# A change to a kernel

A Trainium2 kernel in raw Bass. Each change is traced through the code before it is run; then its result is given, and at the end why.

## The inputs

From the reference program:

~~~python
kernel_name = 'mk_xattn_ffn_d4_seqx_r8_e36f10'
~~~

The reference program's inputs, by name, type and shape:

~~~text
x: float32 [4, 256, 512]
ctx_4096: float32 [4, 64, 512]
L0_xattn_Wq: float32 [1536, 512]
L0_xattn_Wk: float32 [384, 512]
L0_xattn_Wv: float32 [384, 512]
L0_xattn_Wo: float32 [512, 1536]
L0_ffn_w_gate: float32 [1376, 512]
L0_ffn_w_up: float32 [1376, 512]
L0_ffn_w_down: float32 [512, 1376]
L1_ffn_A_w: float32 [512, 512]
L1_ffn_B_w: float32 [512, 512]
L1_ffn_Wq_w: float32 [16, 512]
L1_ffn_keys: float32 [64, 16]
L2_xattn_Wq: float32 [512, 512]
L2_xattn_bq: float32 [512]
L2_xattn_Wk: float32 [512, 512]
L2_xattn_bk: float32 [512]
L2_ffn_gate_w: float32 [513, 3]
L2_ffn_gate_b: float32 [3]
L2_ffn_w1: float32 [3, 512, 512]
L2_ffn_b1: float32 [3, 512]
L2_ffn_w2: float32 [3, 512, 512]
L2_ffn_b2: float32 [3, 512]
L3_xattn_wq: float32 [512, 512]
L3_xattn_wk: float32 [128, 512]
L3_xattn_wv: float32 [128, 512]
L3_xattn_wo: float32 [512, 512]
L3_xattn_ln_w: float32 [512]
L3_ffn_w1: float32 [1376, 512]
L3_ffn_w2: float32 [1376, 512]
L3_ffn_w3: float32 [512, 1376]
~~~

## The kernel

This version passes the check below. Parts that the changes do not touch are left out, as marked.

~~~python
import concourse.bass as bass
from concourse import mybir
from contextlib import ExitStack
import numpy as np
FP32 = mybir.dt.float32
F32R = mybir.dt.float32r
INT32 = mybir.dt.int32
ALU = mybir.AluOpType
ACT = mybir.ActivationFunctionType
AX = mybir.AxisListType
P = 128
B, S, D = 4, 256, 512
CTX = 64
TOK = B * S
TILES = TOK // P
KT = D // P
HALF = TOK // 2
TPH = TILES // 2
# ... lines 19 to 23 left out
F = 1376
FT = (F + P - 1) // P
NE, RANK, TOPK = 64, 8, 16
ROUT = 16
VISION = int(S * 0.3)
MOE = 3
# ... lines 30 to 47 left out
NSLOT = 5
SPLIT_GAP, SPLIT_LEAD = 5.0, 12.0
# ... lines 50 to 54 left out
    for _ in range(count):
# ... lines 56 to 68 left out
    for pairs, sign, compare in ((RISING, 1, ALU.is_gt), (FALLING, -1, ALU.is_le)):
# ... lines 70 to 76 left out
STAIRS = staircase()
# ... lines 78 to 82 left out
def schedule(only=None):
    steps = []
# ... lines 85 to 89 left out
    for n in range(len(units) + PV_LAG):
# ... lines 91 to 100 left out
        if n < len(units):
# ... lines 102 to 112 left out
            if (s, j) == (0, 3):
                steps.append(("stats", 0, 1))
            if (s, j) == (1, 2):
                steps.append(("turn", 0, 1))
            if (s, j) == (G0, 6):
                steps.append(("stats", 1, 0))
            if (s, j) == (G0 + 1, 6):
                steps.append(("turn", 1, 0))
    steps += [("o0", last_stage, i) for i in range(TPH)] + [("stats", 1, 1)]
    if only == 1:
        return steps
    half_f = (FT + 1) // 2
    steps += [("up0", 0, 0), ("turn", 1, 1), ("up0", 0, 1)]
    steps += [("up0", f, hf) for f in range(1, half_f) for hf in range(2)]
    steps += [("down0", 0, t) for t in range(TILES)] + [("router1",)]
    steps += [("up0", f, hf) for f in range(half_f, FT) for hf in range(2)]
    steps += [("down0", 1, t) for t in range(TPH)] + [("stats", 2, 0)]
# ... lines 130 to 165 stand in the diff
        if e == MOE - 1:
            steps.append(("stats", 6, 0))
        steps += [("out2", e, t) for t in range(TPH, TILES)]
        if e + 2 < MOE:
            steps += [("hid2", e + 2, c, hf) for c in range(KT) for hf in range(2)]
    if only != 6:
        steps += [("k3", c) for c in range(KT)] + [("v3", b) for b in range(B)]
    steps += [("turn", 6, 0), ("stats", 6, 1)]
    if only == 6:
        return steps
    steps += [("q3", 0, 0), ("turn", 6, 1)] + [("q3", c, 0) for c in range(1, KT)] + [("q3", c, 1) for c in range(KT)]
    units = [(b, c) for b in range(B) for c in range(KT)]
    steps.append(("keys3", 0, *units[0]))
    for n in range(len(units) + TURN3_LAG + 1):
# ... lines 180 to 189 left out
        if n > TURN3_LAG:
# ... lines 191 to 193 left out
            if (b, c) == (BPH, TPB - 1):
                steps.append(("stats", 7, 0))
            if (b, c) == (BPH, KT - 1):
                steps.append(("turn", 7, 0))
        if n + 1 < len(units):
            steps.append(("keys3", n + 1, *units[n + 1]))
    steps += [("o3", TILES - 2), ("o3", TILES - 1), ("stats", 7, 1)]
    if only == 7:
        return steps
    steps += [("up3", 0, 0), ("turn", 7, 1), ("up3", 0, 1)]
# ... lines 204 to 231 left out
def spread_splits(base, earliest, first_use):
# ... lines 233 to 244 left out
    for i in range(count):
        after = times[at] + SPLIT_GAP if at >= 0 and i > NSLOT else 0
# ... lines 247 to 259 left out
class Signals:
# ... lines 261 to 270 left out
    def mark(self, name, key, by=1):
        shared = SHARED.get(name, name)
        self.count[shared] = self.count.get(shared, 0) + by
        self.at[name, key] = self.count[shared]
        return self.sem(name), by
    def when(self, name, key):
        return self.sem(name), self.known.at[name, key] if self.known else 1
    def next_bank(self, key, *freed_by):
        n = self.bank % NF_BANK
        self.bank += 1
        ended = self.user.get(n, ())
# ... lines 282 to 286 left out
def build(nc, a, out, known, only=None):
    ctx = ExitStack()
    with ctx:
        sig = Signals(nc, ctx, known)
        def sb(name, shape, dt, scope=ctx):
            return scope.enter_context(nc.sbuf_tensor(name, shape, dt))
        x = sb("x", [P, TILES, D], FP32)
        xn = sb("xn", [P, TPH, D], FP32)
        xT = sb("xT", [P, 2, KT, TOK], F32R)
        ctxT = sb("ctxT", [P, 2, KT, B * CTX], F32R)
# ... lines 297 to 303 left out
        mx = sb("mx", [P, 4, 2 * HPC], FP32)
        sm = sb("sm", [P, 4, 2 * HPC], FP32)
        gwf = sb("gwf", [P, KT, 4], FP32)
        gw = sb("gw", [P, 2, KT, 4], F32R)
        gwr = sb("gwr", [P, 4], FP32)
        gbr = sb("gbr", [P, 4], FP32)
        nfs = ExitStack()
        nf_w = sb("nf_w", [P, 2, D], FP32, nfs)
        nf_a = sb("nf_a", [P, 2, D], FP32, nfs)
        nf_r = sb("nf_r", [P, D], FP32, nfs)
        l = ExitStack()
        nf_m = sb("nf_m", [P, 3, 88], FP32, l)
# ... lines 316 to 320 left out
        q0 = sb("q0", [HD0, 2, 2, HPG, HALF], F32R, s0)
# ... lines 322 to 328 left out
        keyT = sb("keyT", [ROUT, NE], FP32, routing)
        rw = sb("rw", [P, 2, KT, NE], F32R, routing)
        l = ExitStack()
        h0 = sb("h0", [P, (FT + 1) // 2, TOK], F32R, l)
        acc0 = sb("acc0", [P, TILES, D], FP32, l)
        g0 = sb("g0", [P, 2, HALF], FP32, l)
        f0 = sb("f0", [P, 2, 4, HALF], FP32, l)
        l.close()
        l = ExitStack()
        ctxN = sb("ctxN", [CTX, 2, B, D], F32R, l)
        e1 = sb("e1", [P, 2, TPB, CTX], FP32, l)
        raw = sb("raw", [CTX, 2, S], FP32, l)
        eT1 = sb("eT1", [CTX, 2, 2, S], F32R, l)
        k2 = sb("k2", [P, 2, KT, B * CTX], F32R, l)
        r1 = sb("r1", [P, 2, TPH, NE], FP32, l)
        gates = sb("gates", [P, TILES, NE], FP32, l)
        m2 = sb("m2", [P, 2, KT, B * CTX], F32R, l)
        c2 = sb("c2", [4, B * CTX], FP32, l)
        c2T = sb("c2T", [CTX, B, 4], FP32, l)
        bq = sb("bq", [P, KT], FP32, l)
        bk = sb("bk", [P, KT], FP32, l)
        bqw = sb("bqw", [P, 2, KT, 4], F32R, l)
        bqf = sb("bqf", [P, KT, 4], FP32, l)
        top8 = sb("top8", [P, 2, TILES, 8], FP32, l)
        zg = sb("zg", [P, 2, D], FP32, l)
        zT = sb("zT", [P, 2, 2, KT, P], F32R, l)
        rawT = sb("rawT", [NE, HALF], FP32, l)
        l.close()
        routing.close()
        nfs.close()
        l = ExitStack()
        h2 = sb("h2", [P, 2, 2, KT, TOK], F32R, l)
        hf2 = sb("hf2", [P, 2, HALF], FP32, l)
        y2 = sb("y2", [P, D], FP32, l)
        b1c = sb("b1c", [P, MOE, KT], FP32, l)
        b2b = sb("b2b", [P, 2, D], FP32, l)
        vis = sb("vis", [P, P], FP32, l)
        txt = sb("txt", [P, P], FP32, l)
        one = sb("one", [P, P], FP32, l)
        row0 = sb("row0", [P, P], FP32, l)
        ab = sb("ab", [P, TILES], FP32, l)
        lg = sb("lg", [P, TILES, 4], FP32, l)
        p8 = sb("p8", [P, TILES, 8], FP32, l)
        t8 = sb("t8", [P, TILES, 8], FP32, l)
        gt = sb("gt", [P, 12, TILES], FP32, l)
        fl = sb("fl", [P, 2, MOE, TILES], FP32, l)
        fb = sb("fb", [P, 2, MOE, TILES], FP32, l)
        cf = sb("cf", [P, MOE, TILES], FP32, l)
        ra = sb("ra", [P, 4, TILES], FP32, l)
        l.close()
        l = ExitStack()
        q3 = sb("q3", [P, KT, TOK], FP32, l)
        kd3 = sb("kd3", [P, 2, HPC, CTX], FP32, l)
        vd3 = sb("vd3", [P, 2, PAIRS, P], FP32, l)
        kr3 = sb("kr3", [P, KT, B * CTX], FP32, l)
        v3 = sb("v3", [CTX, B, KV3 * HD3], FP32, l)
# ... lines 385 to 391 left out
        h3 = sb("h3", [P, 2, (FT + 1) // 2, TOK], F32R, l)
        g3 = sb("g3", [P, 3, HALF], FP32, l)
# ... lines 394 to 401 left out
        nf_out = [dram(f"nf_out{m}", (FT, P, D)) for m in range(3)]
        chunks, chunk_no = [], {}
        def chunk(name, p, dims, loads, dest=None, after=None):
            chunk_no[name] = len(chunks)
            chunks.append((name, p, dims, loads, dest, after))
        def by_k(ap, k0_, k1_):
            return ap.rearrange("(k p) n -> p k n", p=P)[:, k0_:k1_]
        def v0_chunks(hf):
            for i in range(2):
                chunk(("v0", hf, i), P, (2, G0 * HD0), [((slice(None),), by_k(a["L0_wvT"], 2 * i, 2 * i + 2))])
        def qk0_chunks(s):
            for i in range(2):
                chunk(("qk0", s, i), P, (2, (HPG + 1) * HD0),
                      [((slice(None),), by_k(a["L0_wqkT"][s % G0], 2 * i, 2 * i + 2))])
        def o0_chunks(s):
            for i in range(2):
                rows = a["L0_woT"][(s % G0 * HPG + 2 * i) * HD0:(s % G0 * HPG + 2 * i + 2) * HD0]
                chunk(("o0", s, i), HD0, (2, D), [((slice(None),), rows.rearrange("(h p) n -> p h n", p=HD0))])
        v0_chunks(0)
        chunk("ctxT", P, (KT, B * CTX), [((slice(None),), by_k(a["ctxT"], 0, KT))], dest=(ctxT[:, 0], ctxT[:, 1]))
# ... lines 422 to 428 left out
        def ffn_up(name, gate, up, lo, hi):
            for f in range(lo, hi):
                w = fwidth(f)
                chunk((name, f), P, (2, KT, w), [((0,), gate(f)), ((1,), up(f))], after=after_nf(name, 3 * f + 1))
        def ffn_down(name, down, lo, hi):
            for f in range(lo, hi, 2):
                n = min(2, hi - f)
                w = fwidth(f + n - 1)
                if w == P or n == 1:
                    chunk((name, f), w, (n, D), [((i,), down(f + i, w)) for i in range(n)],
                          after=after_nf(name, 3 * (f + n - 1) + 2))
                else:
                    chunk((name, f), P, (1, D), [((0,), down(f, P))], after=after_nf(name, 3 * f + 2))
                    chunk((name, f + 1), w, (1, D), [((0,), down(f + 1, w))], after=after_nf(name, 3 * f + 5))
        def after_nf(name, item):
            return ("nf4_stored", item) if name in ("up3", "down3") else None
        def cols(ap):
            return lambda f: ap.rearrange("(k p) n -> p k n", p=P)[:, :, f * P:f * P + fwidth(f)]
        half_f = (FT + 1) // 2
        for lo, hi in ((0, half_f), (half_f, FT)):
# ... lines 449 to 458 stand in the diff
            for name, ap in (("hid2", a["L2_w1"]), ("out2", a["L2_w2"])):
                for i in range(2):
                    chunk((name, e, i), P, (2, D), [((slice(None),), by_k(ap[e], 2 * i, 2 * i + 2))])
        tail = chunks[-4 * MOE:]
        del chunks[-4 * MOE:]
        names = {c[0]: c for c in tail}
        order = []
        for stage in [("hid2", 0)] + [st_ for e in range(MOE) for st_ in (("hid2", e + 1), ("out2", e)) if st_ != ("hid2", MOE)]:
            order += [(*stage, i) for i in range(2)]
        for n in order:
            chunk(*names[n])
        for i in range(2):
            chunk(("k3", i), P, (2, D), [((slice(None),), by_k(a["L3_wkT"], 2 * i, 2 * i + 2))])
        chunk(("v3", 0), P, (KT, KV3 * HD3), [((slice(None),), by_k(a["L3_wvT"], 0, KT))])
        for i in range(2):
            chunk(("q3", i), P, (2, D), [((slice(None),), by_k(a["L3_wqT"], 2 * i, 2 * i + 2))])
        for i in range(2):
            chunk(("o3", i), P, (2, D), [((slice(None),), by_k(a["L3_woT"], 2 * i, 2 * i + 2))])
        def nf_cols(m):
            return lambda f: nf_out[m][f][:, 0:KT * fwidth(f)].rearrange("p (k n) -> p k n", k=KT)
        for lo, hi in ((0, half_f), (half_f, FT)):
# ... lines 480 to 482 left out
        if only is None or only == 7:
            jobs = []
            for m in range(3):
                for f in range(FT):
                    jobs += [("nf_max", m, f)] + [("nf_turn", m - 1)] * (m > 0 and f == 4)
            jobs.append(("nf_turn", 2))
            items = [(3 * f + m, m, f) for f in range(FT) for m in range(3)]
# ... lines 490 to 507 left out
        steps = []
        if known:
# ... lines 510 to 539 left out
            for i in range(n_chunks):
                after = chunks[i][5]
# ... lines 542 to 567 left out
        def weight(name, part):
            _, p, dims, _, dest, _ = chunks[chunk_no[name]]
# ... lines 570 to 575 left out
        block = ctx.enter_context(nc.Block())
# ... lines 577 to 583 left out
        def _(sp):
# ... lines 585 to 588 left out
            def load_chunk(i):
                name, p, dims, loads, dest, after = chunks[i]
                if i >= 2:
                    sp.wait_ge(*sig.when("weight_low", i - 2))
                if after is not None and after[0] == "nf4_stored":
                    for q in range(2):
                        sp.wait_ge(*sig.when(f"nf4_stored{q}", after[1] - (after[1] - q) % 2))
# ... lines 596 to 601 left out
            def nf_rows(m, f):
# ... lines 603 to 605 left out
                if i >= 4:
                    sp.wait_ge(*sig.when("nf4_max", divmod(i - 4, FT)))
# ... lines 608 to 633 left out
            def nf_load(n, m, f):
# ... lines 635 to 641 left out
                if n >= 2:
                    sp.wait_ge(*sig.when(f"nf4_stored{n % 2}", n - 2))
# ... lines 644 to 650 left out
            def nf_store(n, m, f):
# ... lines 652 to 654 left out
                sp.dma_start(nf_out[m][f][0:rows, 0:size], nf_w[0:rows, n % 2, 0:size])\
                    .then_inc(*sig.mark(f"nf4_stored{n % 2}", n, 16))
            for s in steps:
                if s == ("turn", 0, 0):
# ... lines 659 to 669 left out
        def split_source(i):
            _, p, dims, *_ = chunks[i]
            return flat(staging[0:p, i % 2, 0:int(np.prod(dims))], dims)
        @block.gpsimd
        def _(pool):
# ... lines 675 to 679 left out
            def small_loads(when, pairs):
                for w in when:
                    pool.wait_ge(*sig.when(*w))
                for name, dst, src in pairs:
                    pool.dma_start(dst, src).then_inc(*sig.mark(f"loaded_{name}", 0, 16))
            def split(i):
                pool.wait_ge(*sig.when("weight_high", i))
                _, p, dims, *_ = chunks[i]
                hi, lo = weight(chunks[i][0], 0), weight(chunks[i][0], 1)
# ... lines 689 to 695 stand in the diff
            def keys3(n, b, c):
                if n == 0:
                    pool.wait_ge(*sig.when("head_mask", 0))
                pool.wait_ge(*sig.when("k3_kept", c))
                if n >= 2:
                    pool.wait_ge(*sig.when("scores3_product", (n - 2, TPB - 1)))
                g.tensor_tensor(kd3[:, n % 2], kr3[:, c, b * CTX:(b + 1) * CTX].unsqueeze(1).broadcast_to((P, HPC, CTX)),
                                hm3[:].unsqueeze(2).broadcast_to((P, HPC, CTX)), ALU.mult).then_inc(*sig.mark("keys3", n))
            for s in steps:
# ... lines 705 to 707 left out
                elif kind == "keys3":
                    keys3(*args)
                elif kind == "hid2":
                    hid2(*args)
                elif kind == "o0" and args == (0, 0):
                    small_loads([], [("gwf", gwf[:, :, 0:MOE], a["L2_gw"][0:D].rearrange("(k p) n -> p k n", p=P)),
                                     ("gwr", gwr[:, 0:MOE], a["L2_gw"][D].partition_broadcast(P)),
                                     ("gbr", gbr[:, 0:MOE], a["L2_gb"].partition_broadcast(P))])
                    g.memset(gwf[:, :, MOE:4], 0.0).then_inc(*sig.mark("pool_gate", "pad"))
                elif kind == "up0" and args == (0, 0):
                    small_loads([("o0_product", (2 * G0 - 1, TPH - 1))],
                                [("wq1", wq1[:], a["L1_wq"]), ("keyT", keyT[:], a["L1_keysT"])])
                elif kind == "raw1" and args == (1, 0):
                    small_loads([("down0_product", (1, TILES - 1)), ("x_done", (2, 1))],
                                [("bq", bq[:], a["L2_bq"]), ("bk", bk[:], a["L2_bk"])])
                elif kind == "stats" and args == (5, 1):
                    pool.wait_ge(*sig.when("pv1_product", (2, B - 1, 1)))
                    pool.wait_ge(*sig.when("x_done", (5, 1)))
                    for q in range(2):
                        pool.wait_ge(*sig.when(f"nf4_stored{q}", 3 * FT - 2 + (3 * FT - q) % 2))
                    small_loads([], [("b1c", b1c[:], a["L2_b1"]),
                                     ("b2b", b2b[:], a["L2_b2"][0:2].partition_broadcast(P))])
                    for n, t in (("vis", vis), ("txt", txt), ("one", one), ("row0", row0)):
                        g.memset(t[:], 1.0).then_inc(*sig.mark("pool_gate", n))
                    g.memset(p8[:], -1.0).then_inc(*sig.mark("pool_gate", "p8"))
                    pool.wait_ge(*sig.when("pool_gate", "row0"))
                    for n, t, base_, mult in (("visf", vis, VISION - 1, -1), ("txtf", txt, -VISION, 1), ("row0f", row0, 0, -1)):
                        g.affine_select(out=t[:], in_=t[:], compare_op=ALU.is_ge, fill=0.0, base=base_,
                                        pattern=[[0, P]], channel_multiplier=mult).then_inc(*sig.mark("pool_gate", n))
                elif kind == "out2" and args == (1, 0):
                    small_loads([("out2_added", (0, TILES - 1))], [("b2last", b2b[:, 0], a["L2_b2"][2].partition_broadcast(P))])
                elif kind == "stats" and args == (6, 1):
                    pool.wait_ge(*sig.when("out2_product", (MOE - 1, TILES - 1)))
                    pool.wait_ge(*sig.when("x_done", (6, 1)))
                    small_loads([], [("lnw", lnw[:], a["L3_lnw"])])
# ... lines 743 to 750 left out
        @block.scalar
        def _(act):
# ... lines 753 to 759 left out
            def split(i):
                name, p, dims, loads, dest, after = chunks[i]
                act.wait_ge(*sig.when(f"weight_staged{i % 2}", i))
                if dest is None and slot_no[name] >= NSLOT and known:
                    act.wait_ge(*sig.when(*known.user[("chunk", ring_names[slot_no[name] - NSLOT])]))
                if after is not None and after[0] == "down0_product":
                    act.wait_ge(*sig.when(*after))
                sc.activation(weight(name, 0), split_source(i), ACT.Copy).then_inc(*sig.mark("weight_high", i))
            def turn(layer, hf):
                for c in range(KT):
                    key = (layer, hf, c)
                    dst = xT[:, 0, c, hf * HALF:(hf + 1) * HALF]
# ... lines 772 to 828 left out
            def raw1(layer, b):
# ... lines 830 to 843 left out
            def scores1(layer, b):
# ... lines 845 to 853 left out
            def probs1(layer, b):
# ... lines 855 to 860 left out
            def raw_route1(hf):
                if hf:
                    act.wait_ge(*sig.when("route1_product", 0))
                keep("raw_route1", hf, rawT[:], psum(("raw_route1", hf))[0:NE])
            def route1(hf):
                act.wait_ge(*sig.when("route1_shift", hf))
                sc.activation(r1[:], r1[:], ACT.Exp).then_inc(*sig.mark("route1_exp", hf))
            def router1():
# ... lines 869 to 871 left out
                high("router1", 0, rw[:, 0], psum(("router1",))[:, 0:KT * NE].rearrange("p (k n) -> p k n", k=KT))
            def zt1(t):
                if t >= 2:
                    act.wait_ge(*sig.when("b1_product", t - 2))
                high("zt1", t, zT[:, t % 2, 0], psum(("zt1", t))[:].rearrange("p (k n) -> p k n", k=KT))
            def k2_(c):
                act.wait_ge(*sig.when("loaded_bk", 0))
                high("k2", c, k2[:, 0, c], psum(("k2", c))[:, 0:B * CTX], func=ACT.Identity, bias=bk[:, c:c + 1])
            def m2_(c):
                high("m2", c, m2[:, 0, c], psum(("m2", c))[:, 0:B * CTX])
            def c2_():
                act.wait_ge(*sig.when("c2_product", 0))
                sc.activation(c2[:], psum(("c2",))[0:4, 0:B * CTX], ACT.Copy, scale=D ** -0.5).then_inc(*sig.mark("c2_kept", 0))
            def c2t():
                keep("c2t", 0, c2T[:], psum(("c2t",))[0:CTX, 0:4 * B].rearrange("p (b n) -> p b n", b=B))
            def bias2():
                act.wait_ge(*sig.when("bq_wide", 0))
                sc.activation(bqw[:, 0], bqf[:], ACT.Copy).then_inc(*sig.mark("bq_high", 0))
            def raw_gate2(hf):
                act.wait_ge(*sig.when("gate2_product", 0) if hf else sig.when("route1_product", 1))
                keep("raw_gate2", hf, rawT[0:4], psum(("raw_gate2", hf))[0:4])
            def moe(part):
                if part != 1:
                    return
# ... lines 896 to 902 stand in the diff
                act.wait_ge(*sig.when("hid2_product", (e, c, hf)))
# ... lines 904 to 910 stand in the diff
            def k3_(c):
                keep("k3", c, kr3[:, c], psum(("k3", c))[:, 0:B * CTX])
            def v3_(b):
                keep("v3", b, v3[:, b], psum(("v3", b))[0:CTX, 0:KV3 * HD3])
            def q3_(c, hf):
                keep("q3", (c, hf), q3[:, c, hf * HALF:(hf + 1) * HALF], psum(("q3", c, hf))[:])
# ... lines 917 to 945 left out
            handlers = {"split": split, "turn": turn, "v0": v0_, "k0": k0_, "kc0": kc0_, "q0": q0_, "scores0": scores0,
                        "turn0": turn0, "pv0": pv0, "up0": up0, "down0": down0, "raw1": raw1, "scores1": scores1, "probs1": probs1,
                        "bias2": bias2, "raw_route1": raw_route1, "route1": route1, "router1": router1, "zt1": zt1, "k2": k2_,
# ... lines 949 to 954 left out
        def _(dve):
# ... lines 956 to 961 left out
            def low(stage, key, dst, src, hi):
                dve.wait_ge(*sig.when(f"{stage}_high", key))
                v.tensor_tensor(dst, src, hi.bitcast(FP32), ALU.subtract).then_inc(*sig.mark(f"{stage}_low", key))
# ... lines 965 to 973 left out
            def stats(layer, hf):
# ... lines 975 to 1006 left out
            def turn(layer, hf):
                for c in range(KT):
                    key = (layer, hf, c)
                    cs = slice(hf * HALF, (hf + 1) * HALF)
                    if layer == 6:
                        dve.wait_ge(*sig.when("turn_high", key))
                        v.scalar_tensor_tensor(xT[:, 1, c, cs], psum(("turn", *key))[:], lnw[:, c:c + 1],
                                               xT[:, 0, c, cs].bitcast(FP32), ALU.mult, ALU.subtract)\
# ... lines 1015 to 1039 left out
            def pv0(n, s, bl, h):
                cs = slice(bl * S, (bl + 1) * S)
# ... lines 1042 to 1095 left out
            def down0(part, t):
# ... lines 1097 to 1102 left out
                elif t == 0:
                    dve.wait_ge(*sig.when("h0_done", 2 * FT - 1))
                    dve.wait_ge(*sig.when("sign0", 2 * FT - 1))
# ... lines 1106 to 1112 left out
            def scores1(layer, b):
# ... lines 1114 to 1116 left out
            def probs1(layer, b):
# ... lines 1118 to 1120 left out
            def pv1(layer, b):
# ... lines 1122 to 1125 left out
            def router1():
                dve.wait_ge(*sig.when("gw_high", 0))
                v.tensor_tensor(gw[:, 1], gwf[:], gw[:, 0].bitcast(FP32), ALU.subtract).then_inc(*sig.mark("gw_low", 0))
                low("router1", 0, rw[:, 1], psum(("router1",))[:, 0:KT * NE].rearrange("p (k n) -> p k n", k=KT), rw[:, 0])
            def route1(hf):
                dve.wait_ge(*sig.when("route1_product", hf))
                link(v.tensor_copy(r1[:, 0], psum(("route1", hf))[:, 0:TPH * NE].rearrange("p (t n) -> p t n", t=TPH)))
# ... lines 1133 to 1140 left out
                shift = tops[:, 0, :, 0:1].broadcast_to((P, TPH, NE))
                for i in range(2):
                    ins = v.tensor_tensor(r1[:, i], r1[:, i], shift, ALU.subtract)
                ins.then_inc(*sig.mark("route1_shift", hf))
            def gates1(hf):
                ts = slice(hf * TPH, (hf + 1) * TPH)
                dve.wait_ge(*sig.when("route1_exp", hf))
                link(v.tensor_tensor(r1[:, 0], r1[:, 0], r1[:, 1], ALU.subtract))
                link(v.tensor_reduce(rt[:, 1, ts], r1[:, 0], AX.X, ALU.add))
                link(v.reciprocal(rt[:, 2, ts], rt[:, 1, ts]))
                v.tensor_tensor(gates[:, ts], r1[:, 0], rt[:, 2, ts].unsqueeze(2).broadcast_to((P, TPH, NE)), ALU.mult)\
                    .then_inc(*sig.mark("gates1", hf))
            def z1(t):
                pass
            def zt1(t):
                dve.wait_ge(*sig.when("z1_product", t))
                dve.wait_ge(*sig.when("gates1", t // TPH))
                if t >= 2:
                    dve.wait_ge(*sig.when("zt1_product", t - 2))
                v.tensor_tensor(zg[:, t % 2].rearrange("p (e r) -> p e r", e=NE),
                                psum(("z1", t))[:].rearrange("p (e r) -> p e r", e=NE),
                                gates[:, t].unsqueeze(2).broadcast_to((P, NE, RANK)), ALU.mult)\
                    .then_inc(*sig.mark("gated1", t))
                low("zt1", t, zT[:, t % 2, 1], psum(("zt1", t))[:].rearrange("p (k n) -> p k n", k=KT), zT[:, t % 2, 0])
            def b1(t):
                add_to_x("b1", t, t, psum(("b1", t))[:], scale=2.0)
                if t % TPH == TPH - 1:
                    done(4, t // TPH, "b1_added", t)
            def k2_(c):
                dve.wait_ge(*sig.when("k2_high", c))
                v.scalar_tensor_tensor(k2[:, 1, c], psum(("k2", c))[:, 0:B * CTX], bk[:, c:c + 1],
                                       k2[:, 0, c].bitcast(FP32), ALU.add, ALU.subtract).then_inc(*sig.mark("k2_low", c))
            def m2_(c):
                low("m2", c, m2[:, 1, c], psum(("m2", c))[:, 0:B * CTX], m2[:, 0, c])
            def bias2():
                dve.wait_ge(*sig.when("loaded_bq", 0))
                v.tensor_copy(bqf[:], bq[:].unsqueeze(2).broadcast_to((P, KT, 4))).then_inc(*sig.mark("bq_wide", 0))
                dve.wait_ge(*sig.when("bq_high", 0))
                v.tensor_tensor(bqw[:, 1], bqf[:], bqw[:, 0].bitcast(FP32), ALU.subtract).then_inc(*sig.mark("bq_low", 0))
            def gate2(hf):
                if hf == 0:
                    for q in range(2):
                        dve.wait_ge(*sig.when(f"nf4_stored{q}", 3 * FT - 2 + (3 * FT - q) % 2))
                dve.wait_ge(*sig.when("gate2_product", hf))
                v.tensor_copy(lg[:, hf * TPH:(hf + 1) * TPH, 0:MOE],
                              psum(("gate2", hf))[:, 0:4 * TPH].rearrange("p (t n) -> p t n", t=TPH)[:, :, 0:MOE])\
                    .then_inc(*sig.mark("logits2", hf))
            def moe0():
# ... lines 1189 to 1191 left out
                link(v.tensor_copy(gt[:, 0:3, 0:B], pb[:, 0:3 * B].rearrange("p (a b) -> p a b", a=3)))
                link(v.tensor_tensor(ra[:, 0, 0:B], gt[:, 1, 0:B], gt[:, 2, 0:B], ALU.add))
                link(v.tensor_scalar(ra[:, 0, 0:B], ra[:, 0, 0:B], 1.0 / ((S - VISION) * D), None, ALU.mult))
                link(v.tensor_scalar(ra[:, 1, 0:B], gt[:, 0, 0:B], 1.0 / (VISION * D), 1e-8, ALU.mult, ALU.add))
                link(v.reciprocal(ra[:, 2, 0:B], ra[:, 1, 0:B]))
                ratio = ra[:, 3, :].rearrange("p (b i) -> p b i", i=TPB)
                for i in range(TPB):
                    ins = v.tensor_tensor(ratio[:, :, i], ra[:, 0, 0:B], ra[:, 2, 0:B], ALU.mult)
# ... lines 1200 to 1202 left out
                for e in range(MOE):
                    link(v.scalar_tensor_tensor(lg[:, :, e], ra[:, 3], gwr[:, e:e + 1], lg[:, :, e], ALU.mult, ALU.add))
                    link(v.tensor_scalar(lg[:, :, e], lg[:, :, e], gbr[:, e:e + 1], None, ALU.add))
                link(v.tensor_reduce(gt[:, 0], lg[:, :, 0:MOE], AX.X, ALU.max))
                v.tensor_tensor(lg[:, :, 0:MOE], lg[:, :, 0:MOE], gt[:, 0].unsqueeze(2).broadcast_to((P, TILES, MOE)),
                                ALU.subtract).then_inc(*sig.mark("moe_shift", 0))
            def moe1():
                dve.wait_ge(*sig.when("moe_exp", 0))
                link(v.tensor_reduce(gt[:, 1], lg[:, :, 0:MOE], AX.X, ALU.add))
                link(v.reciprocal(gt[:, 2], gt[:, 1]))
                dve.wait_ge(*sig.when("pool_gate", "p8"))
                link(v.tensor_tensor(p8[:, :, 0:MOE], lg[:, :, 0:MOE], gt[:, 2].unsqueeze(2).broadcast_to((P, TILES, MOE)),
# ... lines 1215 to 1223 left out
            def moe2():
                A_, B_, C_ = (p8[:, :, e] for e in range(MOE))
# ... lines 1226 to 1235 left out
            def moe3():
                dve.wait_ge(*sig.when("choice_product", 0))
                src = psum(("choice",))[:, 0:2 * MOE * TILES].rearrange("p (a b i) -> p a b i", a=2 * MOE, i=TPB)
# ... lines 1239 to 1243 left out
                for e in range(MOE):
                    link(v.tensor_tensor(cf[:, e], fb[:, 0, e], gt[:, 5], ALU.mult))
                    link(v.tensor_tensor(gt[:, 3], fb[:, 1, e], gt[:, 6], ALU.mult))
                    link(v.tensor_tensor(cf[:, e], cf[:, e], gt[:, 3], ALU.add))
# ... lines 1248 to 1254 stand in the diff
                v.tensor_copy(h2[:, e % 2, 0, c, hf * HALF:(hf + 1) * HALF], hf2[:, i % 2])\
                    .then_inc(*sig.mark("h2_high", (e, c, hf)))
            def out2(e, t):
                dve.wait_ge(*sig.when("out2_product", (e, t)))
                dve.wait_ge(*sig.when("loaded_b2last" if e == MOE - 1 else "loaded_b2b", 0))
                if (e, t) != (0, 0):
                    dve.wait_ge(*sig.when("out2_added", (e, t - 1) if t else (e - 1, TILES - 1)))
                link(v.tensor_tensor(y2[:], psum(("out2", e, t))[:], b2b[:, e % 2], ALU.add))
                v.scalar_tensor_tensor(x[:, t], y2[:], cf[:, e, t:t + 1], x[:, t], ALU.mult, ALU.add)\
                    .then_inc(*sig.mark("out2_added", (e, t)))
                if e == MOE - 1 and t % TPH == TPH - 1:
# ... lines 1266 to 1279 left out
            def scores3(n, b, c):
                for i in range(TPB):
# ... lines 1282 to 1286 left out
                    v.tensor_tensor(e3[:, n % E3_RING, i].rearrange("p (h k) -> p h k", h=HPC), src,
                                    mx[:, n % 4, i * HPC:(i + 1) * HPC].unsqueeze(2).broadcast_to((P, HPC, CTX)),
                                    ALU.subtract).then_inc(*sig.mark("shift3", (n, i)))
            def scale3(n):
                for i in range(TPB):
                    dve.wait_ge(*sig.when("exp3", (n, i)))
                    e = e3[:, n % E3_RING, i].rearrange("p (h k) -> p h k", h=HPC)
                    hs = slice(i * HPC, (i + 1) * HPC)
# ... lines 1295 to 1304 left out
            def up3(f, hf):
                w, n = fwidth(f), 2 * f + hf
                cs = slice(hf * HALF, (hf + 1) * HALF)
# ... lines 1308 to 1344 left out
            def nf(n, m, f, j):
# ... lines 1346 to 1356 left out
                bound, compare, first, _ = STAIRS[j - 1]
# ... lines 1358 to 1377 left out
        def _(pe):
# ... lines 1379 to 1412 left out
            def turn(layer, hf):
# ... lines 1414 to 1513 left out
            def raw1(layer, b):
# ... lines 1515 to 1522 left out
            def scores1(layer, b):
# ... lines 1524 to 1528 left out
            def probs1(layer, b):
# ... lines 1530 to 1534 left out
            def pv1(layer, b):
# ... lines 1536 to 1550 left out
            def raw_route1(hf):
# ... lines 1552 to 1555 left out
                product(bank[0:NE], pairs).then_inc(*sig.mark("raw_route1_product", hf))
            def route1(hf):
# ... lines 1558 to 1562 left out
            def z1(t):
# ... lines 1564 to 1569 left out
            def zt1(t):
# ... lines 1571 to 1575 left out
            def b1(t):
# ... lines 1577 to 1582 left out
            def ctx_product(stage, c, moving, freed_by):
# ... lines 1584 to 1590 left out
                product(bank[:, 0:B * CTX], pairs).then_inc(*sig.mark(*user))
            def c2_():
# ... lines 1593 to 1596 left out
                product(bank[0:4, 0:B * CTX], pairs).then_inc(*sig.mark("c2_product", 0))
            def c2t():
# ... lines 1599 to 1603 left out
            def raw_gate2(hf):
                pe.wait_ge(*sig.when("gw_low", 0))
                xt_ready(hf)
                bank = claim(("raw_gate2", hf), ("raw_gate2_kept", hf))
                pairs = [([gw[:, q, k] for q in range(2)], xt(k, hf * HALF, (hf + 1) * HALF)) for k in range(KT)]
                product(bank[0:4], pairs).then_inc(*sig.mark("raw_gate2_product", hf))
            def gate2(hf):
                bank = claim(("gate2", hf), ("logits2", hf))
# ... lines 1612 to 1615 left out
            def moe(part):
                if part == 3:
                    pe.wait_ge(*sig.when("choice2", 0))
                    bank = claim(("choice",), ("choice_taken", 0))
                    mm(bank[:, 0:2 * MOE * TILES], row0[:], fl[:].rearrange("p c e t -> p (c e t)"), start=True, stop=True)\
# ... lines 1621 to 1626 left out
                even = ab[:].rearrange("p (b i) -> p i b", i=TPB)
                for i, (mask, src) in enumerate(((vis, even[:, 0]), (txt, even[:, 0]), (one, even[:, 1]))):
                    ins = mm(bank[:, i * B:(i + 1) * B], mask[:], src, start=True, stop=True)
                ins.then_inc(*sig.mark("strength_product", 0))
            def hid2(e, c, hf):
                user = ("hid2_product", (e, c, hf))
                w = [need(("hid2", e, i), user) for i in range(2)]
                xt_ready(hf)
                bank = claim(("hid2", e, c, hf), ("hid2_value", (e, c, hf)))
                pairs = [([w[k // 2][q][:, k % 2, c * P:(c + 1) * P] for q in range(2)], xt(k, hf * HALF, (hf + 1) * HALF))
                         for k in range(KT)]
                product(bank[:], pairs).then_inc(*sig.mark(*user))
            def out2(e, t):
                user = ("out2_product", (e, t))
                w = [need(("out2", e, i), user) for i in range(2)]
                pe.wait_ge(*sig.when("h2_low", (e, KT - 1, t // TPH)))
                bank = claim(("out2", e, t), ("out2_added", (e, t)))
                pairs = [([h2[:, e % 2, q, k, t * P:(t + 1) * P] for q in range(2)], [w[k // 2][q][:, k % 2] for q in range(2)])
                         for k in range(KT)]
                product(bank[:], pairs).then_inc(*sig.mark(*user))
            def v3_(b):
                user = ("v3_product", b)
                w = need(("v3", 0), user)
                bank = claim(("v3", b), ("v3_kept", b))
# ... lines 1651 to 1654 left out
            def q3_(c, hf):
# ... lines 1656 to 1659 left out
                pairs = [([w[k // 2][q][:, k % 2, c * P:(c + 1) * P] for q in range(2)], xt(k, hf * HALF, (hf + 1) * HALF))
# ... lines 1661 to 1739 left out
        def _(sp):
# ... lines 1741 to 1787 left out
    for _ in range(2):
# ... lines 1789 to 1792 left out
~~~

## The check

Each version is built for the chip and then run in the instruction-level simulator with its race detector on. The run must end, and the outputs must be finite and agree with the reference within bounds. A version can fail by a data race, a semaphore race, a deadlock, NaN or inf, wrong values, a read of memory that it has not written, or a refusal by the build. The simulator fills memory that was never written with NaN and refuses most reads of bytes that still belong to an earlier tile.

## Change 1, to the kernel above

~~~diff
--- before.py
+++ after.py
@@ -130,36 +130,30 @@
     steps += [("down0", 1, t) for t in range(TPH, TILES)] + [("turn", 2, 0), ("stats", 2, 1)]
     if only == 2:
         return steps
-    steps += [("raw1", 1, 0), ("raw1", 1, 1), ("scores1", 1, 0), ("scores1", 1, 1), ("turn", 2, 1), ("probs1", 1, 0),
-              ("raw1", 1, 2), ("pv1", 1, 0), ("probs1", 1, 1), ("scores1", 1, 2), ("pv1", 1, 1), ("stats", 3, 0),
-              ("raw1", 1, 3), ("probs1", 1, 2), ("scores1", 1, 3), ("pv1", 1, 2), ("turn", 3, 0), ("probs1", 1, 3),
-              ("raw_route1", 0), ("pv1", 1, 3), ("stats", 3, 1)]
+    steps += [("k2", 0), ("raw1", 1, 0), ("raw1", 1, 1), ("k2", 1), ("scores1", 1, 0), ("bias2",), ("k2", 2),
+              ("scores1", 1, 1), ("turn", 2, 1), ("probs1", 1, 0), ("k2", 3), ("raw1", 1, 2), ("pv1", 1, 0),
+              ("probs1", 1, 1), ("raw1", 1, 3), ("c2",), ("scores1", 1, 2), ("pv1", 1, 1), ("stats", 3, 0),
+              ("m2", 0), ("probs1", 1, 2), ("scores1", 1, 3), ("m2", 1), ("pv1", 1, 2), ("m2", 2), ("turn", 3, 0),
+              ("raw_route1", 0), ("probs1", 1, 3), ("z1", 0), ("c2t",), ("route1", 0), ("pv1", 1, 3), ("m2", 3),
+              ("gates1", 0), ("stats", 3, 1)]
     if only == 3:
         return steps
-    steps += [("route1", 0), ("turn", 3, 1), ("raw_route1", 1), ("z1", 0), ("gates1", 0)]
+    after = {0: [("turn", 3, 1), ("raw_route1", 1)], 1: [("route1", 1)], 2: [("gates1", 1)],
+             4: [("stats", 4, 0)], 6: [("turn", 4, 0), ("raw1", 2, 0), ("raw1", 2, 1)],
+             7: [("scores1", 2, 0), ("scores1", 2, 1)]}
     for t in range(TILES):
-        if t + 1 < TILES:
-            steps.append(("z1", t + 1))
-        steps.append(("zt1", t))
-        if t >= 1:
-            steps.append(("b1", t - 1))
-        if t < 2:
-            steps.append(("route1", 1) if t == 0 else ("gates1", 1))
-        if t - 1 == TPH - 1:
-            steps.append(("stats", 4, 0))
-    steps += [("b1", TILES - 1)] + [("k2", c) for c in range(KT)] + [("bias2",), ("c2",), ("turn", 4, 0), ("stats", 4, 1)]
+        steps += [("z1", t + 1)] * (t not in (0, 6, 7)) + [("zt1", t)] + [("b1", t - 1)] * (t > 0) + after.get(t, [])
+        steps += [("z1", t + 1)] * (t in (0, 6))
+    steps += [("probs1", 2, 0), ("b1", TILES - 1), ("stats", 4, 1)]
     if only == 4:
         return steps
-    steps += [("m2", c) for c in range(KT)] + [("c2t",)]
-    steps += [("raw1", 2, 0), ("raw1", 2, 1), ("scores1", 2, 0), ("scores1", 2, 1), ("turn", 4, 1), ("probs1", 2, 0),
-              ("raw1", 2, 2), ("pv1", 2, 0), ("probs1", 2, 1), ("scores1", 2, 2), ("pv1", 2, 1), ("stats", 5, 0),
-              ("raw1", 2, 3), ("probs1", 2, 2), ("scores1", 2, 3), ("pv1", 2, 2), ("turn", 5, 0), ("probs1", 2, 3),
-              ("raw_gate2", 0), ("pv1", 2, 3), ("stats", 5, 1)]
+    steps += [("pv1", 2, 0), ("probs1", 2, 1), ("pv1", 2, 1), ("stats", 5, 0), ("turn", 4, 1), ("raw1", 2, 2), ("raw1", 2, 3),
+              ("scores1", 2, 2), ("scores1", 2, 3), ("turn", 5, 0), ("raw_gate2", 0), ("probs1", 2, 2), ("gate2", 0),
+              ("pv1", 2, 2), ("probs1", 2, 3), ("hid2", 0, 0, 0), ("pv1", 2, 3), ("stats", 5, 1)]
     if only == 5:
         return steps
-    steps += [("gate2", 0), ("hid2", 0, 0, 0), ("turn", 5, 1), ("hid2", 0, 0, 1), ("raw_gate2", 1), ("gate2", 1)]
-    for i in range(2 * (KT - 1)):
-        steps += [("moe", i)] * (i < 4) + [("hid2", 0, 1 + i // 2, i % 2)]
+    steps += [("hid2", 0, c, 0) for c in range(1, KT)] + [("turn", 5, 1), ("raw_gate2", 1), ("hid2", 0, 0, 1), ("gate2", 1)]
+    steps += [("moe", 0), ("hid2", 0, 1, 1), ("moe", 1), ("hid2", 0, 2, 1), ("moe", 2), ("hid2", 0, 3, 1), ("moe", 3)]
     steps += [("hid2", 1, c, hf) for c in range(KT) for hf in range(2)]
     for e in range(MOE):
         steps += [("out2", e, t) for t in range(TPH)]
@@ -449,10 +443,12 @@
             ffn_up("up0", cols(a["L0_wgT"]), cols(a["L0_wuT"]), lo, hi)
             ffn_down("down0", lambda f, w: a["L0_wdT"][f * P:f * P + w], lo, hi)
         for i in range(2):
+            chunk(("k2", i), P, (2, D), [((slice(None),), by_k(a["L2_wkT"], 2 * i, 2 * i + 2))])
+        for i in range(2):
             chunk(("ctxN", i), CTX, (2, D),
                   [((slice(None),), a["ctx"][2 * i:2 * i + 2].rearrange("b s d -> s b d"))],
                   dest=(ctxN[:, 0, 2 * i:2 * i + 2], ctxN[:, 1, 2 * i:2 * i + 2]), after=("down0_product", (1, TILES - 1)))
-        for name, ap in (("z1", a["L1_aT"]), ("b1", a["L1_bT"]), ("k2", a["L2_wkT"]), ("m2", a["L2_wq"])):
+        for name, ap in (("m2", a["L2_wq"]), ("z1", a["L1_aT"]), ("b1", a["L1_bT"])):
             for i in range(2):
                 chunk((name, i), P, (2, D), [((slice(None),), by_k(ap, 2 * i, 2 * i + 2))])
         for e in range(MOE):
@@ -689,7 +685,7 @@
                 g.tensor_tensor(lo, split_source(i), hi.bitcast(FP32), ALU.subtract).then_inc(*sig.mark("weight_low", i))
             def hid2(e, c, hf):
                 pool.wait_ge(*sig.when("h2_high", (e, c, hf)))
-                i = (e * KT + c) * 2 + hf
+                i = 2 * KT * e + (hf * KT + c if e == 0 else 2 * c + hf)
                 cs = slice(hf * HALF, (hf + 1) * HALF)
                 g.tensor_tensor(h2[:, e % 2, 1, c, cs], hf2[:, i % 2], h2[:, e % 2, 0, c, cs].bitcast(FP32),
                                 ALU.subtract).then_inc(*sig.mark("h2_low", (e, c, hf)))
@@ -896,7 +892,7 @@
                 act.wait_ge(*sig.when("moe_shift", 0))
                 sc.activation(lg[:, :, 0:MOE], lg[:, :, 0:MOE], ACT.Exp).then_inc(*sig.mark("moe_exp", 0))
             def hid2(e, c, hf):
-                i = (e * KT + c) * 2 + hf
+                i = 2 * KT * e + (hf * KT + c if e == 0 else 2 * c + hf)
                 if i == 0:
                     for q in range(2):
                         act.wait_ge(*sig.when(f"nf4_stored{q}", 3 * FT - 2 + (3 * FT - q) % 2))
@@ -904,7 +900,7 @@
                 act.wait_ge(*sig.when("loaded_b1c", 0))
                 if i >= 2:
                     e_, r_ = divmod(i - 2, 2 * KT)
-                    act.wait_ge(*sig.when("h2_low", (e_, r_ // 2, r_ % 2)))
+                    act.wait_ge(*sig.when("h2_low", (e_, r_ % KT, r_ // KT) if e_ == 0 else (e_, r_ // 2, r_ % 2)))
                 func = (ACT.Tanh, ACT.Gelu, ACT.Silu)[e]
                 sc.activation(hf2[:, i % 2], psum(("hid2", e, c, hf))[:], func, bias=b1c[:, e, c:c + 1])\
                     .then_inc(*sig.mark("hid2_value", (e, c, hf)))
@@ -1248,7 +1244,7 @@
             def moe(part):
                 (moe0, moe1, moe2, moe3)[part]()
             def hid2(e, c, hf):
-                i = (e * KT + c) * 2 + hf
+                i = 2 * KT * e + (hf * KT + c if e == 0 else 2 * c + hf)
                 dve.wait_ge(*sig.when("hid2_value", (e, c, hf)))
                 if e >= 2:
                     dve.wait_ge(*sig.when("out2_product", (e - 2, TILES - 1)))
~~~

### Trace

1. Hunks in order.
   - `schedule`: k2, bias2, c2, m2 and c2t move into layer 1's attention. z1, route1 and gates1 shift, and layer 2's raw1/scores1/probs1 start inside the b1 loop. `("turn", 4, 1)` moves behind `("stats", 5, 0)`. `("gate2", 0)` and `("hid2", 0, 0, 0)` move ahead of `("pv1", 2, 3)` and `("stats", 5, 1)`. Touched: all engine orders, banks, xT, xn, k2, m2, raw, hf2, h2.
   - Chunks: k2 goes before ctxN; m2 goes before z1 and b1. Touched: staging pair and weight ring.
   - Pool `hid2`: index i for expert 0 becomes `hf * KT + c`, touching hf2 slots.
   - ACT `hid2`: same index, and the inverse in the `h2_low` wait.
   - DVE `hid2`: same index.

2. The index first. For e = 0, i = 4*hf + c: (0,0) gives 0, (3,0) gives 3, (0,1) gives 4, (3,1) gives 7. The schedule issues expert 0 as (c,0) for c = 0..3, then (0,1), (1,1), (2,1), (3,1), so i runs 0..7. For e = 1, i = 8 + 2c + hf, and the step loop is c outer, hf inner, giving 8..15.
   The inverse wait: i = 2 gives divmod(0, 8) = (0,0), key (0,0,0). i = 5 gives r_ = 3, key (0,3,0). i = 8 gives (0,6), key (0, 6 % 4, 6 // 4) = (0,2,1), whose i is 4+2 = 6. i = 10 gives (1,0), key (1,0,0). Each wait names the previous user of slot i % 2, so the hf2 ring closes on `act.wait_ge(*sig.when("h2_low", (e_, r_ % KT, r_ // KT) if e_ == 0 ...`.

3. k2 moved early: does it write over h0 or acc0 while they are alive? Those buffers were closed before the layer 1 group was allocated, so they may share bytes. ACT `k2_` waits `loaded_bk`. Pool issues that load at step `("raw1", 1, 0)`, after `("down0_product", (1, TILES - 1)), ("x_done", (2, 1))`. The last PE reads of h0 and the last layer 0 additions are thus behind it. DVE writes the low half only after `k2_high`. The memory order holds.

4. Does k2(0) standing before raw1(1,0) make a cycle? ACT is held at k2(0) until Pool reaches raw1(1,0). Pool has no k2 branch in its printed chain, so k2(0) alone does not hold it. A split placed between the two steps would: Pool `split` waits `weight_high`, which ACT would give only after k2(0). Where splits land is decided in `spread_splits` and lines 510-539, which are left out. This stays open as possible, not certain.

5. bias2 and c2: `bqf` is written after `loaded_bq`, issued at the same Pool step. bias2 comes later than raw1(1,0) in the list, so its load has already been issued in Pool order. `c2_` on ACT waits `c2_product`. These have their writers.

6. xn has one half only: `xn = sb("xn", [P, TPH, D], FP32)`. The order is now stats(4,1), pv1(2,0), probs1(2,1), pv1(2,1), stats(5,0), turn(4,1). Does stats(5,0) overwrite the data of half (4,1) before PE transposes it? The guard would be in lines 975-1006, left out. If DVE waits there for the transposes of (4,1), PE can run ahead to them, because PE and DVE are separate queues. The printed lines do not decide it.

7. z1 reads xT while turn(4,0) rewrites half 0. z1(t) for t = 0..3 would use half 0. z1(7) is issued at the end of trip t = 6, after turn(4,0), and uses tokens 896..1023, in half 1. PE issues turn(4,0) after z1(0..3). The Trainium skill's TensorE page states that matmuls complete in program order, so a wait on the turn product covers them; the exact wait is left out.

8. Now the earlier hid2(0,0,0). The relevant tail of the list is probs1(2,3), hid2(0,0,0), pv1(2,3), stats(5,1). The bias b1c for it is read by ACT: `act.wait_ge(*sig.when("loaded_b1c", 0))`. Who issues that load, and when?
   The only printed issuer is Pool, under `elif kind == "stats" and args == (5, 1):`, through `small_loads([], [("b1c", b1c[:], a["L2_b1"]), ...`. The load therefore sits at step stats(5,1) in Pool's stream.

9. Does Pool get to stats(5,1)? Its loop is `for s in steps:` with `elif kind == "hid2": hid2(*args)`. At step hid2(0,0,0), ahead of stats(5,1), it emits `pool.wait_ge(*sig.when("h2_high", (e, c, hf)))` with (0,0,0).
   - `h2_high` (0,0,0) is marked by DVE's `v.tensor_copy(h2[:, e % 2, 0, c, ...], hf2[:, i % 2])`, which follows `dve.wait_ge(*sig.when("hid2_value", (e, c, hf)))`.
   - `hid2_value` (0,0,0) is marked by ACT's activation, which follows the wait on `loaded_b1c`.
   - `loaded_b1c` reaches 16 only from the DMA that Pool issues after its hid2(0,0,0).
   Pool waits for DVE, DVE for ACT, ACT for a DMA behind Pool's own wait. That is a closed cycle. The semaphore for b1c starts at 0 and nothing else printed raises it.

10. Can another path break it? A second cycle lies on the same step. Even if Pool reached stats(5,1), it waits `("pv1_product", (2, B - 1, 1))` and `("x_done", (5, 1))`. The second needs the layer 2 additions of batch 3, which DVE does in pv1(2,3), behind its own hid2(0,0,0). DVE is held there by `hid2_value`, hence by b1c. So the load also depends on DVE passing the point where DVE waits for the load.
    The old order had `("stats", 5, 1)` first and hid2(0,0,0) afterwards, so both dependencies pointed backwards.

11. Remaining places. Expert 0 writes h2 only after ACT's and DVE's waits, and nothing reaches it. gate2(0) writes `lg`, behind the `nf4_stored` waits; its alias with layer 1 buffers such as e1 or eT1, still in use by probs1(2,3), rests on addresses, and its order is not closed by a printed line. It would matter as a possible race. The chunk order puts m2 before z1, matching first use m2(0) before z1(0), and k2 before ctxN, matching k2(0) before the first attention.

12. Weighing: the cycle of steps 8 to 10 is certain on every schedule that keeps the printed step order. The split placement, the xn guard and the `lg` alias are only possible. Everything before the cycle is expected to run unless one of those is met. Forecast: Pool, ACT and DVE stop at hid2(0,0,0), and the run does not end.

Verdict before the run: it deadlocks (chance of passing: 3 in 100).

### Result

The version deadlocked.

~~~text
DeadlockException: Deadlock detected!
simulate(): machine quiescent with 27 timeline(s) still parked — deadlock:
  core 0 I-1020: parked on SemWait { wait: SyncWait { sync_type: semaphore, id: 135, ant_name: Some("h2_high"), wait_mode: sem_ge_imm, wait_value: Some(1), wait_reg: None }, receive_overhead_ns: 35 }
  core 0 I-14458: parked on SemWait { wait: SyncWait { sync_type: semaphore, id: 186, ant_name: Some("normalised"), wait_mode: sem_ge_imm, wait_value: Some(45), wait_reg: None }, receive_overhead_ns: 29 }
  core 0 I-2674: parked on SemWait { wait: SyncWait { sync_type: semaphore, id: 138, ant_name: Some("loaded_b1c"), wait_mode: sem_ge_imm, wait_value: Some(16), wait_reg: None }, receive_overhead_ns: 8 }
  core 0 I-6757: parked on SemWait { wait: SyncWait { sync_type: semaphore, id: 177, ant_name: Some("hid2_value"), wait_mode: sem_ge_imm, wait_value: Some(1), wait_reg: None }, receive_overhead_ns: 7 }
[cut]
~~~

## Trying a fix

Steps 8 to 10 found it: Pool is parked on `h2_high` at 1, DVE on `hid2_value` at 1, ACT on `loaded_b1c` at 16; the list is cut. `("hid2", 0, 0, 0)` must follow `("stats", 5, 1)`, because advancing the load would drop its guarding waits.

~~~diff
--- before.py
+++ after.py
@@ -150,8 +150,8 @@
     steps += [("pv1", 2, 0), ("probs1", 2, 1), ("pv1", 2, 1), ("stats", 5, 0), ("turn", 4, 1), ("raw1", 2, 2), ("raw1", 2, 3),
               ("scores1", 2, 2), ("scores1", 2, 3), ("turn", 5, 0), ("raw_gate2", 0), ("probs1", 2, 2), ("gate2", 0),
-              ("pv1", 2, 2), ("probs1", 2, 3), ("hid2", 0, 0, 0), ("pv1", 2, 3), ("stats", 5, 1)]
+              ("pv1", 2, 2), ("probs1", 2, 3), ("pv1", 2, 3), ("stats", 5, 1)]
     if only == 5:
         return steps
-    steps += [("hid2", 0, c, 0) for c in range(1, KT)] + [("turn", 5, 1), ("raw_gate2", 1), ("hid2", 0, 0, 1), ("gate2", 1)]
+    steps += [("hid2", 0, c, 0) for c in range(KT)] + [("turn", 5, 1), ("raw_gate2", 1), ("hid2", 0, 0, 1), ("gate2", 1)]
     steps += [("moe", 0), ("hid2", 0, 1, 1), ("moe", 1), ("hid2", 0, 2, 1), ("moe", 2), ("hid2", 0, 3, 1), ("moe", 3)]
     steps += [("hid2", 1, c, hf) for c in range(KT) for hf in range(2)]
~~~

Pool now issues the `b1c` load before its first `h2_high` wait, and DVE finishes `pv1(2, 3)` before `hid2_value`. Expert 0 still runs i from 0 to 7, so the `hf2` ring is unchanged. `("gate2", 0)` stays early, and DVE had already passed it to reach `hid2_value`. The remaining risk is a later fault that the deadlock hid: an alias of `lg`, a left-out guard, or a split placement. Passing is more likely than not. Chance of passing: 70 in 100.

The patched version passed the check.

The run confirms that the patched order ends and passes the check; it was not run on a chip. The patch cures the fault and gives up one overlap of the change: `("hid2", 0, 0, 0)` ahead of `("pv1", 2, 3)` and `("stats", 5, 1)`. The cause's "must follow" is too strong: a `b1c` allocated beside `gbr` and loaded at `("o0", 0, 0)` would also break the cycle; whether the earlier `hf2` and `h2` writes are then safe was not run.

## Why change 1 failed

The deciding rule comes from the code: a wait cannot be met by an increment issued behind it in a cycle of waits. In the kernel before the change, `("stats", 5, 1)` preceded every `hid2`, which protected these same lines. A chip would hang as well; the Trainium skill's page "Debugging Trainium Hangs" lists unsatisfiable semaphore waits as a cause of hangs. No chip run is shown.

The trace in hindsight. The trace's forecast was right, and steps 8 and 9 decided it. The index arithmetic of step 2 recounts correctly. Step 1 is wrong on one detail that decides nothing: `("probs1", 2, 0)` stands after the loop over `t`, just before the last `b1`, and not inside it.

Steps 4, 6, 7, 10 and 11 rested partly on left-out lines. ACT reached its wait for `b1c`, so step 4's possible cycle at `k2(0)` did not occur in that run.

The patched version keeps the early `("gate2", 0)`, the new places of `stats(5, 0)` and `turn(4, 1)`, and the allocations as they were. It passed with the race detector on, so the doubts about `xn`, `xT` and `lg` led to no failure there. The printed lines still do not show which waits or addresses keep them apart.

Step 10's second dependency, through `x_done` and `pv1(2, 3)`, was not isolated by any run: the patch moves `hid2(0, 0, 0)` behind both `pv1(2, 3)` and `stats(5, 1)` at once.

To carry over. When a step is moved earlier in a schedule shared by several engines, list every signal, such as a load's completion, that its handlers wait for. Then check that no wait that the issuing engine must pass before that signal, a load's own waits included, depends on what those handlers do after waiting for it.
